# A change to a kernel

A Trainium2 kernel in raw Bass. Each change is traced through the code before it is run; then its result is given, and at the end why.

## The inputs

From the reference program:

~~~python
kernel_name = 'mk_rec_standalone_d1_rec_r8_6dc839'
~~~

The reference program's inputs, by name, type and shape:

~~~text
r_Xi: int32 [2048, 32]
L0_rec_Xv: float32 [2048, 32, 1]
L0_rec_tables: float32 [32, 6250, 64]
L0_rec_Wqkv: float32 [3, 192, 64]
L0_rec_bqkv: float32 [3, 192]
L0_rec_Wo: float32 [3, 64, 64]
L0_rec_bo: float32 [3, 64]
L0_rec_Wr: float32 [64, 64]
L0_rec_br: float32 [64]
L0_rec_gamma: float32 [64]
L0_rec_beta: float32 [64]
L0_rec_Wf: float32 [2048, 1]
L0_rec_bf: float32 [1]
L0_rec_W1: float32 [2048, 1024]
L0_rec_b1: float32 [1024]
L0_rec_W2: float32 [1024, 512]
L0_rec_b2: float32 [512]
L0_rec_Wd: float32 [512, 1]
L0_rec_bd: float32 [1]
~~~

## The kernel

This version passes the check below. Parts that the changes do not touch are left out, as marked.

~~~python
from contextlib import ExitStack
import concourse.bass as bass
from concourse import mybir
F32 = mybir.dt.float32
F32R = mybir.dt.float32r
BF16 = mybir.dt.bfloat16
I32 = mybir.dt.int32
ALU = mybir.AluOpType
ACT = mybir.ActivationFunctionType
AX = mybir.AxisListType
B, F, V, E, H, L = 2048, 32, 6250, 64, 4, 3
HD = E // H
D1, D2 = 1024, 512
P = 128
NJ = B // P
NDG = NJ // 2
PAIRS = 16
TOK = PAIRS * F
NT = B // (2 * PAIRS)
PB = P // PAIRS
PQ = PAIRS // 4
SLOTS = NT * L
INFLIGHT = 8
BODY = INFLIGHT * L
LEAD = 8
AHEAD = 3
XB = 4
TURNS = (SLOTS - LEAD) // BODY
KC = F * E // P
KC2 = D1 // P
EPS = 1e-5
SCALE = 1.0 / float(HD) ** 0.5
VC = E + H
def build(nc, Xi, Xv, tables, WqkvT, bqkv, WoT, bo, WrT, br, gamma, beta, Wf, bf,
          W1, b1, W2, b2, Wd, bd, ident_in, out):
    xT_dram = nc.dram_tensor("xT_scratch", (NT, P, TOK), F32, kind="Internal").ap()
    v_dram = nc.dram_tensor("v_scratch", (2, P, TOK), F32, kind="Internal").ap()
    with ExitStack() as ctx:
        def sb(name, shape, dt=F32, to=ctx):
            return to.enter_context(nc.sbuf_tensor(name, shape, dt))
        def sem(name):
            return ctx.enter_context(nc.semaphore(name))
        bank = [ctx.enter_context(nc.psum_tensor(f"bank{i}", [P, 512], F32)) for i in range(8)]
        C = {
            "ident": sb("ident", [P, P]),
            "dnn": sb("dnn", [P, NJ]),
            "w": sb("w", [P, L, 5 * P]),
            "bq": sb("bq", [P, L]),
            "bk": sb("bk", [P, L]),
            "bqm": sb("bqm", [P, L, 2]),
            "gmask": sb("gmask", [P, 2]),
            "qmask": sb("qmask", [P, 2]),
            "hmask": sb("hmask", [P, H]),
            "gam": sb("gam", [P, 1]),
            "bet": sb("bet", [P, 1]),
            "wf": sb("wf", [P, F]),
            "bfd": sb("bfd", [P, 2]),
            "ones3": sb("ones3", [3, P], BF16),
            "bias3": sb("bias3", [3, L, 3, P], BF16),
            "mhalf": sb("mhalf", [P, 2 * PQ]),
        }
        phase_one(nc, sb, sem, bank, C, xT_dram, Xi, Xv, tables, WqkvT, bqkv, WoT, bo, WrT, br,
                  gamma, beta, Wf, bf, W1, b1, W2, b2, Wd, bd, ident_in)
        phase_two(nc, ctx, sb, sem, bank, C, xT_dram, v_dram, out)
def phase_one(nc, sb, sem, bank, C, xT_dram, Xi, Xv, tables, WqkvT, bqkv, WoT, bo, WrT, br,
              gamma, beta, Wf, bf, W1, b1, W2, b2, Wd, bd, ident_in):
    ident, dnn, w, ones3, bias3 = (C[x] for x in ("ident", "dnn", "w", "ones3", "bias3"))
    with ExitStack() as ph:
        def s1(name, shape, dt=F32):
            return sb(name, shape, dt, ph)
        w1 = s1("w1", [P, KC, D1])
        w2 = s1("w2", [P, KC2, D2])
        wd_b = s1("wd_b", [P, D2])
        bias_m = s1("bias_m", [3, D1 + D2])
        bias_m3 = s1("bias_m3", [3, D1 + D2], BF16)
        bias_a = s1("bias_a", [3, L, 2, P])
        keep = s1("keep", [3, 2])
        bv = s1("bv", [P, L])
        bv3 = s1("bv3", [P, L, 3])
# ... lines 80 to 86 left out
        xt = s1("xt", [P, P, F])
        et = [s1(f"et{g}", [P, KC, P]) for g in range(2)]
        turn = s1("turn", [1, 1])
        h1 = [s1(f"h1_{u}", [P, D1]) for u in range(2)]
# ... lines 91 to 101 left out
        consts_loaded = sem("consts_loaded")
# ... lines 103 to 107 left out
        prep = sem("prep")
        mlp_bias = sem("mlp_bias")
        att_prep = sem("att_prep")
# ... lines 111 to 115 left out
        xt_turned = sem("xt_turned")
        xt_copied = sem("xt_copied")
        xt_stored = sem("xt_stored")
        h1_done = sem("h1_done")
        h1_relu = sem("h1_relu")
# ... lines 121 to 126 left out
        QC, KCOL, VCOL, RC, OC = (i * P for i in range(5))
        block = ph.enter_context(nc.Block())
        def over_steps(eng, step, first, stop):
            for j in range(first, 2):
                step(j, j % 2, j // 2)
            turns = (min(stop, NJ - 1) - 2) // 2
            with eng.Fori(0, turns) as k:
                for g in range(2):
                    step(2 * k + 2 + g, g, k + 1)
            for j in range(2 + 2 * turns, stop):
                step(j, j % 2, j // 2)
        @block.sync
        def _(sp):
            sp.dma_start(xi[:], Xi.rearrange("(p j) f -> p (j f)", j=NJ)).then_inc(xi_loaded, 16)
            sp.dma_start(ident[:], ident_in).then_inc(setup_loaded, 16)
            sp.dma_start(xv[:], Xv.rearrange("(p j) f o -> p (j f o)", j=NJ)).then_inc(setup_loaded, 16)
            sp.dma_start(bias_m[:, 0:D1], b1.partition_broadcast(3)).then_inc(b_loaded, 16)
            sp.dma_start(bias_m[:, D1:D1 + D2], b2.partition_broadcast(3)).then_inc(b_loaded, 16)
            for i in range(W1_PARTS):
                c = slice(i * KC // W1_PARTS, (i + 1) * KC // W1_PARTS)
                sp.dma_start(w1[:, c, :], W1.rearrange("(c p) n -> p c n", p=P)[:, c, :]).then_inc(w1_loaded[i], 16)
            sp.dma_start(w2[:], W2.rearrange("(c p) n -> p c n", p=P)).then_inc(w2_loaded, 16)
            sp.dma_start(wd_b[:], Wd.rearrange("n o -> (n o)").partition_broadcast(P)).then_inc(w2_loaded, 16)
            sp.wait_ge(consts_zeroed, 1)
            for l in range(L):
                for g in range(2):
                    rows = slice(E * g, E * g + E)
                    for col, part_w in ((QC, WqkvT[l, :, 0:E]), (KCOL, WqkvT[l, :, E:2 * E]),
                                        (VCOL, WqkvT[l, :, 2 * E:3 * E]), (RC, WrT), (OC, WoT[l])):
                        sp.dma_start(w[rows, l, col + E * g:col + E * g + E], part_w).then_inc(consts_loaded, 16)
                    with nc.allow_non_contiguous_dma(reason="64 bias values"):
                        for b, at in ((C["bq"], 0), (C["bk"], E), (bv, 2 * E)):
                            sp.dma_start(b[rows, l:l + 1], bqkv[l, at:at + E].rearrange("(e o) -> e o", o=1)
                                         ).then_inc(consts_loaded, 16)
                    sp.dma_start(bias_a[:, l, 0, rows], br.partition_broadcast(3)).then_inc(consts_loaded, 16)
                    sp.dma_start(bias_a[:, l, 1, rows], bo[l].partition_broadcast(3)).then_inc(consts_loaded, 16)
            with nc.allow_non_contiguous_dma(reason="small constants"):
                for g in range(2):
                    rows = slice(E * g, E * g + E)
                    sp.dma_start(C["gam"][rows, :], gamma.rearrange("(e o) -> e o", o=1)).then_inc(consts_loaded, 16)
                    sp.dma_start(C["bet"][rows, :], beta.rearrange("(e o) -> e o", o=1)).then_inc(consts_loaded, 16)
                    sp.dma_start(C["wf"][rows, :], Wf.rearrange("(f e) o -> e (f o)", e=E)).then_inc(consts_loaded, 16)
                sp.dma_start(C["bfd"][:, 0:1], bf.partition_broadcast(P)).then_inc(consts_loaded, 16)
                sp.dma_start(C["bfd"][:, 1:2], bd.partition_broadcast(P)).then_inc(consts_loaded, 16)
            with sp.Fori(0, NDG) as d:
                sp.wait_ge(xt_copied, 8 * d + 8)
                for g in range(2):
                    sp.dma_start(xT_dram[bass.ds(d * PB, PB), E * g:E * g + E].rearrange("t p c -> p t c"),
                                 xt[g:P:2, :, :].rearrange("p (t a) f -> p t (a f)", t=PB)).then_inc(xt_stored, 16)
            sp.wait_ge(xt_stored, 32 * NDG)
        n_consts = 16 * (L * 2 * 10 + 6 + 2)
        @block.gpsimd
        def _(pool):
            pool.iota(base[:], [[V, F]], base=0, channel_multiplier=0).then_inc(base_ready, 1)
            pool.memset(turn[:], 0.0).then_inc(base_ready, 1)
            pool.memset(C["mhalf"][:], -0.5).then_inc(base_ready, 1)
            pool.wait_ge(base_ready, 3)
            pool.wait_ge(idx_all, 4)
            rows = tables.rearrange("f v e -> (f v) e")
            def step(j, g, half):
                if half is not 0:
                    pool.wait_ge(gathered[g], 16 * F * half)
                    pool.wait_ge(scaled, j - 1)
                pool.tensor_copy(idx[g][:], xi[:, bass.ds(j * F, F)] if half is not 0
                                 else xi[:, j * F:j * F + F]).then_inc(idx_cur, 1)
                pool.wait_ge(idx_cur, j + 1)
                pool.tensor_tensor(turn[:], turn[:], turn[:], ALU.mult).then_inc(gather_turn, 1)
                for f in range(F):
                    pool.indirect_dma_start(emb[g][:, f, :], None, rows,
                                            bass.IndirectOffsetOnAxis(idx[g][:, f:f + 1], 0)
                                            ).then_inc(gathered[g], 16)
            over_steps(pool, step, 0, NJ)
        @block.vector
        def _(dve):
# ... lines 201 to 218 left out
            def split(rows, parts, done):
                for i in range(2):
                    dve.tensor_copy(parts, rows).then_inc(done, 1)
                    dve.wait_ge(done, 2 * i + 1)
                    dve.scalar_tensor_tensor(rows, parts, keep[:, i:i + 1], rows, ALU.mult, ALU.add).then_inc(done, 1)
                    dve.wait_ge(done, 2 * i + 2)
                dve.tensor_copy(parts, rows).then_inc(done, 1)
            split(bias_m[:], bias_m3[:], mlp_bias)
            def scale(j, g, half):
                dve.wait_ge(gathered[g], 16 * F * (half + 1))
                if half is not 0:
                    dve.wait_ge(xt_turned, 8 * half)
                xvj = xv[:, bass.ds(j * F, F)] if half is not 0 else xv[:, j * F:j * F + F]
                dve.tensor_tensor(pairs[:, :, :, g], emb[g][:],
                                  xvj.rearrange("p (f o) -> p f o", o=1).to_broadcast([P, F, E]),
                                  ALU.mult).then_inc(scaled, 1)
            def copy_et(j, g, c):
                dve.wait_ge(et_turned, 4 * j + c + 1)
                dve.tensor_copy(et[g][:, 4 * c:4 * c + 4, :],
                                bank[(2, 3, 7, 2)[c]][:, :].rearrange("p (a b) -> p a b", a=4)).then_inc(et_copied, 1)
            def copy_h1t(j, c):
                dve.wait_ge(h1t_turned, 2 * j + c + 1)
                dve.tensor_copy(h1t[:, 4 * c:4 * c + 4, :],
                                bank[(3, 7)[c]][:, :].rearrange("p (a b) -> p a b", a=4)).then_inc(h1t_copied, 1)
            def step(j, g, half):
                more = j is not NJ - 1 and j is not NJ
                if more:
                    scale(j + 1, 1 - g, half + g)
                    for c in range(3):
                        copy_et(j + 1, 1 - g, c)
                if j is not 0:
                    copy_h1t(j - 1, 0)
                if more:
                    copy_et(j + 1, 1 - g, 3)
                if j is not 0:
                    copy_h1t(j - 1, 1)
                    dve.wait_ge(h2_relu, j)
                    dve.tensor_tensor_reduce(h2w[:], h2[:], wd_b[:], 1.0, 0.0, ALU.mult, ALU.add,
                                             logit[:]).then_inc(dnn_done, 1)
                    dve.wait_ge(dnn_done, j)
                    dve.tensor_copy(dnn[:, bass.ds(j - 1, 1)] if not isinstance(j, int) else dnn[:, j - 1:j],
                                    logit[:]).then_inc(dnn_stored, 1)
                    dve.wait_ge(dnn_stored, j)
# ... lines 262 to 266 left out
            gmask, hmask, qmask = C["gmask"], C["hmask"], C["qmask"]
            dve.wait_ge(consts_loaded, n_consts)
            dve.tensor_copy(bv3[:], bv[:].rearrange("p (l o) -> p l o", o=1).to_broadcast([P, L, 3])).then_inc(bv_ready, 1)
            dve.tensor_reduce(gmask[:], ident[:].rearrange("p (g c) -> p g c", g=2), AX.X, ALU.add).then_inc(prep, 1)
            dve.tensor_reduce(hmask[:], ident[:].rearrange("p (g h d) -> p h g d", g=2, h=H), AX.XY, ALU.add).then_inc(prep, 1)
            dve.wait_ge(prep, 5)
            dve.tensor_scalar(qmask[:], gmask[:], SCALE, None, ALU.mult).then_inc(prep, 1)
            dve.wait_ge(prep, 6)
            for g in range(2):
                dve.tensor_scalar(C["bqm"][:, :, g], C["bq"][:], qmask[:, g:g + 1], None, ALU.mult).then_inc(prep, 1)
            dve.wait_ge(bv_done, 1)
            dve.tensor_tensor(bias_a[:, :, 1, :], bias_a[:, :, 1, :],
                              bank[6][0:3, 0:L * P].rearrange("p (l c) -> p l c", l=L), ALU.add).then_inc(prep, 1)
            dve.wait_ge(prep, 9)
            dve.memset(bias3[:, :, 0, :], 0.0).then_inc(prep, 1)
            split(bias_a[:], bias3[:, :, 1:3, :], att_prep)
        @block.scalar
        def _(act):
            def step(j, g, half):
                if j is not NJ:
                    for n in range(2):
                        act.wait_ge(h1_done, 2 * j + n + 1)
                        act.activation(h1[g][:, 512 * n:512 * n + 512], bank[4 + n][:, :],
                                       ACT.Relu).then_inc(h1_relu, 1)
                        if n == 0 and g == 0:
                            if half is not 0:
                                act.wait_ge(xt_stored, 32 * half)
                            for c in range(8):
                                act.wait_ge(xt_turned, 8 * half + c + 1)
                                act.activation(xt[:, :, 4 * c:4 * c + 4].rearrange("p a f -> p f a"),
                                               bank[c % 2][:, :].rearrange("p (f a) -> p f a", f=4),
                                               ACT.Copy).then_inc(xt_copied, 1)
                if j is not 0:
                    act.wait_ge(h2_done, j)
                    if j is not 1:
                        act.wait_ge(dnn_done, j - 1)
                    act.activation(h2[:], bank[6][:, :], ACT.Relu).then_inc(h2_relu, 1)
            over_steps(act, step, 0, NJ + 1)
        @block.tensor
        def _(pe):
            def turn_et(j, g, c):
                for i in range(4):
                    f = 2 * (4 * c + i)
                    last = pe.transpose(bank[(2, 3, 7, 2)[c]][:, P * i:P * i + P],
                                        pairs[:, f:f + 2, :, g].rearrange("p f e -> p (f e)"), ident[:])
                last.then_inc(et_turned, 1)
            def turn_h1(j, g, c):
                for i in range(4):
                    m = 4 * c + i
                    last = pe.transpose(bank[(3, 7)[c]][:, P * i:P * i + P], h1[g][:, P * m:P * m + P], ident[:])
                last.then_inc(h1t_turned, 1)
            def half_h1(j, g, n):
                if j is not 0:
                    pe.wait_ge(h1_relu, 2 * (j - 1) + n + 1)
                cols = slice(512 * n, 512 * n + 512)
                pe.matmul(bank[4 + n][:, :], ones3[:], bias_m3[:, cols], start=True, stop=False)
                for c in range(KC):
                    if j is 0 and n == 0 and c % (KC // W1_PARTS) == 0:
                        pe.wait_ge(w1_loaded[c * W1_PARTS // KC], 16)
                    last = pe.matmul(bank[4 + n][:, :], et[g][:, c, :], w1[:, c, cols],
                                     start=False, stop=(c == KC - 1))
                last.then_inc(h1_done, 1)
            def step(j, g, half):
                more = j is not NJ - 1 and j is not NJ
                if j is not NJ:
                    pe.wait_ge(et_copied, 4 * j + 4)
                    half_h1(j, g, 0)
                if j is not 0 and j is not 1:
                    pe.wait_ge(h1t_copied, 2 * (j - 1))
                if more:
                    pe.wait_ge(scaled, j + 2)
                    for c in range(3):
                        turn_et(j + 1, 1 - g, c)
                if j is not 0:
                    pe.wait_ge(h1_relu, 2 * j)
                    if more:
                        pe.wait_ge(et_copied, 4 * (j + 1) + 2)
                    turn_h1(j - 1, 1 - g, 0)
                if more:
                    pe.wait_ge(et_copied, 4 * (j + 1) + 1)
                    turn_et(j + 1, 1 - g, 3)
                if j is not 0:
                    if more:
                        pe.wait_ge(et_copied, 4 * (j + 1) + 3)
                    turn_h1(j - 1, 1 - g, 1)
                if g == 0 and j is not NJ:
                    for c in range(8):
                        if half is not 0 or c >= 2:
                            pe.wait_ge(xt_copied, 8 * half + c - 1)
                        for i in range(4):
                            last = pe.transpose(bank[c % 2][:, P * i:P * i + P],
                                                pairs[:, 4 * c + i, :, :].rearrange("p e g -> p (e g)"), ident[:])
                        last.then_inc(xt_turned, 1)
                if j is not NJ:
                    half_h1(j, g, 1)
                if j is not 0:
                    if j is not 1:
                        pe.wait_ge(h2_relu, j - 1)
                    else:
                        pe.wait_ge(w2_loaded, 32)
                    pe.matmul(bank[6][:, :], ones3[:], bias_m3[:, D1:D1 + D2], start=True, stop=False)
                    pe.wait_ge(h1t_copied, 2 * j)
                    for c in range(KC2):
                        last = pe.matmul(bank[6][:, :], h1t[:, c, :], w2[:, c, :],
                                         start=False, stop=(c == KC2 - 1))
                    last.then_inc(h2_done, 1)
# ... lines 373 to 380 left out
            pe.wait_ge(bv_ready, 1)
            pe.wait_ge(h2_relu, NJ)
            for l in range(L):
                last = pe.matmul(bank[6][0:3, P * l:P * l + P], bv3[:, l, :], w[:, l, OC:OC + P], start=True, stop=True)
            last.then_inc(bv_done, 1)
def phase_two(nc, ctx, sb, sem, bank, C, xT_dram, v_dram, out):
    QC, KCOL, VCOL, RC, OC = (i * P for i in range(5))
    ident, dnn, w, bk, bqm, gmask, qmask, hmask, gam, bet, wf, bfd, ones3, bias3, mhalf = (
        C[n] for n in "ident dnn w bk bqm gmask qmask hmask gam bet wf bfd ones3 bias3 mhalf".split())
    turn = sb("turn2", [1, 1])
    wh = sb("wh", [P, L, 4 * P], F32R)
    wl = sb("wl", [P, L, 4 * P], F32R)
    x = [sb(f"x{i}", [P, TOK]) for i in range(XB)]
    xh = [sb(f"xh{i}", [P, TOK], F32R) for i in range(XB)]
# ... lines 395 to 402 left out
    vbd = [sb(f"vbd{i}", [P, 4, VC, 2 * PQ]) for i in range(3)]
# ... lines 404 to 409 left out
    on = sb("on", [P, 2 * PQ, E])
# ... lines 411 to 418 left out
    xn = sb("xn", [P, 2 * PQ, E])
    res = sb("res", [P, NJ])
    names = """turn_ready vbd_zeroed vbd_ready
        wh_ready wl_ready xh_ready xl_ready k_done q_done vr_done s_done0 s_done1 pv_done ot_done o_done xt_done
        k_ready q_ready kh_turn kh_ready r_ready v_ready ot_ready x_ready
        max_ready0 max_ready1 s_sub0 s_sub1 exp_done0 exp_done1 pt_turned0 pt_turned1 pt_ready0 pt_ready1
        rden_ready on_ready y_sum_ready y_ready ysum_ready cen_ready sq_ready sqs_ready var_ready
        rstd_ready xn_ready xw_ready z_ready att_done res_step out_stored""".split()
    S = {n: sem(n) for n in names}
# ... lines 428 to 430 left out
    def after(b, k, per=1):
        return (b + 1) * per + BODY * per * k
    def after_of(b, k, per, n):
        return (b // n + 1) * per + BODY // n * per * k
    def loads_of_x(b, k):
        i = b % BODY // XB
        return (b // BODY * (INFLIGHT // XB) + i + 1) * 16 + INFLIGHT // XB * 16 * k
    def over_slots(eng, stages):
        for m in range(LEAD):
            stages(m, 0)
        with eng.Fori(0, TURNS) as k:
            for m in range(LEAD, LEAD + BODY):
                stages(m, k)
        for m in range(LEAD + BODY * TURNS, SLOTS + 6):
            stages(m, 0)
    def over_groups(row, n):
        return row.rearrange("p (o c) -> p o c", o=1).to_broadcast([3, n, TOK // n])
    def live(n):
        return 0 <= n < SLOTS
    block = ctx.enter_context(nc.Block())
    @block.sync
    def _(sp):
        def load_x(b, k):
            i = b % XB
            tile = INFLIGHT * (b // BODY) + b % BODY
            if k is not 0 or b >= XB:
                sp.wait_ge(S["xl_ready"], after(b - XB, k))
            sp.dma_start(x[i][:], xT_dram[bass.ds(INFLIGHT * k + tile, 1)].rearrange("t p c -> (t p) c")
                         if k is not 0 else xT_dram[tile]).then_inc(x_loaded[i], 16)
        def stages(m, k):
            n = m + AHEAD + 1
            if live(n) and n % BODY < INFLIGHT:
                load_x(n, k)
            if live(m - 1):
                n = m - 1
                i = n % 2
                if n < 3:
                    sp.wait_ge(S["vbd_ready"], 1)
                sp.wait_ge(S["v_ready"], after(n, k))
                sp.dma_start(v_dram[i], v[i][:, :, :, :].rearrange("p e g a -> p (e g a)")).then_inc(v_stored[i], 16)
                sp.wait_ge(v_stored[i], after_of(n, k, 16, 2))
                src = v_dram[i].rearrange("(a t) (h c) -> h t a c", a=4, h=H)
                for h in range(H):
                    sp.dma_start(vbd[n % 3][F * h:F * h + F, :, HD * h:HD * h + HD, :].rearrange("t a d c -> t a (d c)"),
                                 src[h]).then_inc(v_loaded[n % 3], 16)
        for b in range(AHEAD + 1):
            load_x(b, 0)
        over_slots(sp, stages)
        sp.wait_ge(S["res_step"], 3)
        sp.dma_start(out.rearrange("(p j) o -> p (j o)", j=NJ), res[:]).then_inc(S["out_stored"], 16)
        sp.wait_ge(S["out_stored"], 16)
    @block.gpsimd
    def _(pool):
        pool.memset(turn[:], 0.0).then_inc(S["turn_ready"], 1)
        pool.wait_ge(S["turn_ready"], 1)
        def stages(m, k):
            if live(m):
                i = m % 2
                pool.wait_ge(S["k_ready"], after(m, k))
                if m >= 2:
                    pool.wait_ge(S["s_done1"], after(m - 2, k))
                pool.tensor_tensor(turn[:], turn[:], turn[:], ALU.mult).then_inc(S["kh_turn"], 1)
                for h in range(H):
                    last = pool.tensor_scalar(kh[i][:, :, h, :], kt[:].rearrange("p (a f) -> p a f", f=F),
                                              hmask[:, h:h + 1], 1.0, ALU.mult, ALU.mult)
                last.then_inc(S["kh_ready"], 1)
            if live(m - 4):
                pool.wait_ge(S["var_ready"], after(m - 4, k))
                pool.tensor_tensor(rstd[:], var[:], mhalf[:], ALU.pow).then_inc(S["rstd_ready"], 1)
        over_slots(pool, stages)
    @block.scalar
    def _(act):
        def copy_x(c, k):
            if c < 0:
                return
            if live(c) and c % BODY < INFLIGHT:
                act.wait_ge(x_loaded[c % XB], loads_of_x(c, k))
                if c >= XB:
                    act.wait_ge(S["vr_done"], after(c - XB, k))
                act.activation(xh[c % XB][:], x[c % XB][:], ACT.Copy).then_inc(S["xh_ready"], 1)
            n = c - INFLIGHT
            if live(n):
                act.wait_ge(S["xt_done"], after(n, k))
                if n % BODY // INFLIGHT == L - 1:
                    act.wait_ge(S["xw_ready"], 1 + INFLIGHT * (n // BODY + k) + n % INFLIGHT)
# ... lines 516 to 521 left out
        def stages(m, k):
            if live(m):
                l = m % BODY // INFLIGHT
                act.wait_ge(S["k_done"], after(m, k))
                if m >= 1:
                    act.wait_ge(S["kh_ready"], after(m - 1, k))
                act.activation(kt[:], bank[1][:, :], ACT.Identity, bias=bk[:, l:l + 1]).then_inc(S["k_ready"], 1)
            if live(m - 2):
                for a in range(2):
                    turned(m - 2, k, a)
            if live(m):
                act.wait_ge(S["q_done"], after(m, k))
                if m >= 2:
                    act.wait_ge(S["s_done1"], after(m - 2, k))
                for g in range(2):
                    last = query(m, g)
                last.then_inc(S["q_ready"], 1)
            if live(m - 4):
                act.wait_ge(S["cen_ready"], after(m - 4, k))
                if m >= 5:
                    act.wait_ge(S["sqs_ready"], after(m - 5, k))
                act.activation(sq[:, :, :], cen[:, :, :], ACT.Square).then_inc(S["sq_ready"], 1)
            copy_x(m + AHEAD, k)
            if live(m):
                act.wait_ge(S["vr_done"], after(m, k))
                if m >= 2:
                    act.wait_ge(v_stored[m % 2], after_of(m - 2, k, 16, 2))
                if m >= 3:
                    act.wait_ge(S["pv_done"], after(m - 3, k))
                for a in range(2):
                    last = act.activation(v[m % 2][:, :, :, 2 * a:2 * a + 2].rearrange("p e g a -> p a g e"),
                                          bank[2 + a][:, :].rearrange("p (a c) -> p a c", a=2)[:, :, 0:P]
                                          .rearrange("p a (g e) -> p a g e", g=2), ACT.Copy)
                last.then_inc(S["v_ready"], 1)
                if m >= 4:
                    act.wait_ge(S["y_sum_ready"], after(m - 4, k))
                for a in range(2):
                    last = act.activation(r[m % 4][:, 2 * a:2 * a + 2, :],
                                          bank[2 + a][:, :].rearrange("p (a c) -> p a c", a=2)[:, :, P:2 * P], ACT.Relu)
                last.then_inc(S["r_ready"], 1)
            if live(m - 1):
                exp(m - 1, k, 0)
            if live(m - 3):
                act.wait_ge(S["ot_done"], after(m - 3, k))
                if m >= 4:
                    act.wait_ge(S["o_done"], after(m - 4, k))
                act.activation(ot[:], bank[0][:, :], ACT.Copy).then_inc(S["ot_ready"], 1)
            if live(m - 1):
                exp(m - 1, k, 1)
        def query(m, g):
            l = m % BODY // INFLIGHT
            return act.activation(qg[m % 2][:, :, g, :], bank[0][:, :].rearrange("p (a f) -> p a f", f=F),
                                  ACT.Identity, bias=bqm[:, l, g:g + 1], scale=qmask[:, g:g + 1])
        def exp(n, k, a):
            act.wait_ge(S[f"s_sub{a}"], after(n, k))
            if n >= 1:
                act.wait_ge(S[f"pt_turned{a}"], after(n - 1, k))
            act.activation(pr[:, a, :], s[:, a, :, :].rearrange("p a b -> p (a b)"), ACT.Exp).then_inc(S[f"exp_done{a}"], 1)
        def turned(n, k, a):
            act.wait_ge(S[f"pt_turned{a}"], after(n, k))
            if n >= 2 and a == 0:
                act.wait_ge(S["pv_done"], after(n - 2, k))
            act.activation(pt[n % 2][:, a, :], bank[4 + a][:, :], ACT.Copy).then_inc(S[f"pt_ready{a}"], 1)
        for c in range(AHEAD):
            copy_x(c, 0)
        over_slots(act, stages)
    @block.vector
    def _(dve):
        dve.tensor_copy(wh[:], w[:, :, 0:4 * P]).then_inc(S["wh_ready"], 1)
        dve.wait_ge(S["wh_ready"], 1)
        dve.tensor_tensor(wl[:], w[:, :, 0:4 * P], wh[:], ALU.subtract).then_inc(S["wl_ready"], 1)
        for i in range(3):
            dve.memset(vbd[i][:, :, :, :], 0.0).then_inc(S["vbd_zeroed"], 1)
        dve.wait_ge(S["vbd_zeroed"], 3)
        for i in range(3):
            for h in range(H):
                last = dve.memset(vbd[i][F * h:F * h + F, :, E + h:E + h + 1, :], 1.0)
        last.then_inc(S["vbd_ready"], 1)
        for i in range(2):
            dve.memset(xf[i][:], 0.0).then_inc(S["xw_ready"], 1)
        dve.memset(rden[:], 0.0).then_inc(S["z_ready"], 1)
        dve.wait_ge(S["z_ready"], 1)
        def scores(a):
            return bank[4 + a][:, :].rearrange("p (a b) -> p a b", b=F)
        def maximum(n, k, a):
            dve.wait_ge(S[f"s_done{a}"], after(n, k))
            if n >= 1:
                dve.wait_ge(S[f"s_sub{a}"], after(n - 1, k))
            dve.tensor_reduce(smax[:, a, :], scores(a), AX.X, ALU.max).then_inc(S[f"max_ready{a}"], 1)
        def subtract(n, k, a):
            dve.wait_ge(S[f"max_ready{a}"], after(n, k))
            if n >= 1:
                dve.wait_ge(S[f"exp_done{a}"], after(n - 1, k))
            dve.tensor_tensor(s[:, a, :, :], scores(a),
                              smax[:, a, :].rearrange("p (a o) -> p a o", o=1).to_broadcast([P, PAIRS, F]),
                              ALU.subtract).then_inc(S[f"s_sub{a}"], 1)
        def logit(n, k):
            t = INFLIGHT * (n // BODY + k) + n % INFLIGHT
            dve.wait_ge(S["x_ready"], after(n, k))
            dve.wait_ge(S["z_ready"], t + 1)
            dve.tensor_tensor(xw[:], xf[n % 2][:], wf[:].rearrange("p (o f) -> p o f", o=1).to_broadcast([P, PAIRS, F]),
                              ALU.mult).then_inc(S["xw_ready"], 1)
            dve.wait_ge(S["xw_ready"], t + 3)
            cols = bass.ds(t * PAIRS, PAIRS) if k is not 0 else slice(t * PAIRS, (t + 1) * PAIRS)
            dve.tensor_reduce(z[:, cols], xw[:], AX.X, ALU.add).then_inc(S["z_ready"], 1)
        def lower_x(c, k):
            if live(c):
                dve.wait_ge(S["xh_ready"], after(c, k))
                if c % BODY >= INFLIGHT:
                    dve.wait_ge(S["x_ready"], after(c - INFLIGHT, k))
                if c >= XB:
                    dve.wait_ge(S["vr_done"], after(c - XB, k))
                dve.tensor_tensor(xl[c % XB][:], x[c % XB][:], xh[c % XB][:], ALU.subtract).then_inc(S["xl_ready"], 1)
        def stages(m, k):
            if live(m - 4):
                n = m - 4
                dve.wait_ge(S["o_done"], after(n, k))
                dve.wait_ge(S["r_ready"], after(n, k))
                dve.tensor_tensor(y[:].rearrange("p a e -> p (a e)"), bank[0][:, :],
                                  r[n % 4][:].rearrange("p a c -> p (a c)"), ALU.add).then_inc(S["y_sum_ready"], 1)
                dve.wait_ge(S["y_sum_ready"], after(n, k))
                dve.tensor_scalar(y[:], y[:], 0.0, None, ALU.max).then_inc(S["y_ready"], 1)
                dve.wait_ge(S["y_ready"], after(n, k))
                dve.tensor_reduce(ysum[:], y[:], AX.X, ALU.add).then_inc(S["ysum_ready"], 1)
                dve.wait_ge(S["ysum_ready"], after(n, k))
                dve.scalar_tensor_tensor(cen[:], ysum[:].rearrange("p (a o) -> p a o", o=1).to_broadcast([P, 2 * PQ, E]),
                                         -1.0 / E, y[:], ALU.mult, ALU.add).then_inc(S["cen_ready"], 1)
            if live(m - 6) and (m - 6) % BODY // INFLIGHT == L - 1:
                logit(m - 6, k)
            if live(m - 4):
                n = m - 4
                dve.wait_ge(S["sq_ready"], after(n, k))
                dve.tensor_reduce(sqs[:], sq[:], AX.X, ALU.add).then_inc(S["sqs_ready"], 1)
                dve.wait_ge(S["sqs_ready"], after(n, k))
                if n >= 1:
                    dve.wait_ge(S["rstd_ready"], after(n - 1, k))
                dve.tensor_scalar(var[:], sqs[:], 1.0 / E, EPS, ALU.mult, ALU.add).then_inc(S["var_ready"], 1)
            lower_x(m + AHEAD, k)
            if live(m - 1):
                for a in range(2):
                    maximum(m - 1, k, a)
                    subtract(m - 1, k, a)
            if live(m - 4):
                n = m - 4
                dve.wait_ge(S["rstd_ready"], after(n, k))
                if n >= 1:
                    dve.wait_ge(S["xt_done"], after(n - 1, k))
                dve.tensor_tensor(xn[:], cen[:], rstd[:].rearrange("p (a o) -> p a o", o=1).to_broadcast([P, 2 * PQ, E]),
                                  ALU.mult).then_inc(S["xn_ready"], 1)
            if live(m - 2):
                n = m - 2
                dve.wait_ge(S["pv_done"], after(n, k))
                if n >= 1:
                    dve.wait_ge(S["ot_done"], after(n - 1, k))
                for a in range(2):
                    last = dve.reciprocal(rden[:, PQ * a:PQ * a + PQ, :],
                                          bank[6 + a][:, 0:4 * VC].rearrange("p (a c) -> p a c", a=4)[:, :, E:VC])
                last.then_inc(S["rden_ready"], 1)
                dve.wait_ge(S["rden_ready"], after(n, k))
                for a in range(2):
                    last = dve.tensor_tensor(
                        on[:, PQ * a:PQ * a + PQ, :].rearrange("p a (h d) -> p a h d", h=H),
                        bank[6 + a][:, 0:4 * VC].rearrange("p (a c) -> p a c", a=4)[:, :, 0:E]
                        .rearrange("p a (h d) -> p a h d", h=H),
                        rden[:, PQ * a:PQ * a + PQ, :].rearrange("p a (h o) -> p a h o", o=1).to_broadcast([P, PQ, H, HD]),
                        ALU.mult)
                last.then_inc(S["on_ready"], 1)
        for c in range(AHEAD):
            lower_x(c, 0)
        over_slots(dve, stages)
        dve.wait_ge(S["att_done"], 1)
        dve.tensor_tensor(res[:], bank[2][:, 0:NJ], dnn[:], ALU.add).then_inc(S["res_step"], 1)
        for i in range(2):
            dve.wait_ge(S["res_step"], i + 1)
            dve.tensor_scalar(res[:], res[:], bfd[:, i:i + 1], None, ALU.add).then_inc(S["res_step"], 1)
    @block.tensor
    def _(pe):
        def projection(out, col, l, i):
            pe.matmul(out, wh[:, l, col:col + P], xh[i][:], start=True, stop=False)
            pe.matmul(out, wl[:, l, col:col + P], xh[i][:], start=False, stop=False)
            return pe.matmul(out, wh[:, l, col:col + P], xl[i][:], start=False, stop=True)
        def stages(m, k):
            if live(m):
                l = m % BODY // INFLIGHT
                i = m % XB
                pe.wait_ge(S["xh_ready"], after(m, k))
                pe.wait_ge(S["xl_ready"], after(m, k))
                if m >= 6:
# ... lines 710 to 720 left out
            if live(m):
                if m >= 4:
                    pe.wait_ge(S["y_sum_ready"], after(m - 4, k))
                elif m >= 1:
                    pe.wait_ge(S["q_ready"], after(m - 1, k))
                projection(bank[0][:, :], QC, l, i).then_inc(S["q_done"], 1)
            if live(m - 5):
                n = m - 5
# ... lines 729 to 733 left out
                for a in range(PQ):
                    last = pe.transpose(bank[1][:, P * a:P * a + P], xn[:, 2 * a:2 * a + 2, :], ident[:])
                last.then_inc(S["xt_done"], 1)
            if live(m):
                if m >= 1:
                    pe.wait_ge(S["r_ready"], after(m - 1, k))
                for half in range(2):
                    out = bank[2 + half]
                    pe.matmul(out[:, :], ones3[:], over_groups(bias3[:, l, 0:2, :].rearrange("p a c -> p (a c)"), 2),
                              start=True, stop=False)
                    for a in range(2):
                        cols = slice(256 * a, 256 * a + 256)
                        toks = slice(P * (2 * half + a), P * (2 * half + a) + P)
                        pe.matmul(out[:, cols], xh[i][:, toks], wh[:, l, VCOL:VCOL + 2 * P], start=False, stop=False)
                        pe.matmul(out[:, cols], xh[i][:, toks], wl[:, l, VCOL:VCOL + 2 * P], start=False, stop=False)
                        last = pe.matmul(out[:, cols], xl[i][:, toks], wh[:, l, VCOL:VCOL + 2 * P],
                                         start=False, stop=(a == 1))
                last.then_inc(S["vr_done"], 1)
            if live(m - 1):
                n = m - 1
# ... lines 754 to 773 left out
            if live(m - 2):
# ... lines 775 to 780 left out
                for a in range(PQ):
                    for p4 in range(4):
                        pair = 4 * a + p4
                        for g in range(2):
                            c = VC * (2 * (a % 2) + g)
                            i = 2 * pair + g
                            last = pe.matmul(bank[6 + a // 2][F * p4:F * p4 + F, c:c + VC],
                                             pt[n % 2][:, i // 16, F * (i % 16):F * (i % 16) + F],
                                             vbd[n % 3][:, p4, :, PQ * g + a], start=True, stop=True)
                last.then_inc(S["pv_done"], 1)
            if live(m - 3):
                n = m - 3
                ln = n % BODY // INFLIGHT
                pe.wait_ge(S["ot_ready"], after(n, k))
                pe.matmul(bank[0][:, :], ones3[:], over_groups(bias3[:, ln, 2, :], PQ), start=True, stop=False)
                for a in range(PQ):
                    last = pe.matmul(bank[0][:, P * a:P * a + P], ot[:, P * a:P * a + P], w[:, ln, OC:OC + P],
                                     start=False, stop=(a == PQ - 1))
                last.then_inc(S["o_done"], 1)
        pe.wait_ge(S["wl_ready"], 1)
        over_slots(pe, stages)
        pe.wait_ge(S["z_ready"], NT + 1)
# ... lines 803 to 805 left out
def kernel(**inputs):
# ... lines 807 to 809 left out
    def n(name):
        return np.asarray(inputs["L0_rec_" + name])
# ... lines 812 to 825 left out
    args = [nc.dram_tensor(f"in_{k}", a.shape, mybir.dt.from_np(a.dtype), kind="ExternalInput").ap()
            for k, a in arrays.items()]
    args.append(nc.dram_tensor("out_y", (B, 1), F32, kind="ExternalOutput").ap())
# ... lines 829 to 832 left out
~~~

## The check

Each version is built for the chip and then run in the instruction-level simulator with its race detector on. The run must end, and the outputs must be finite and agree with the reference within bounds. A version can fail by a data race, a semaphore race, a deadlock, NaN or inf, wrong values, a read of memory that it has not written, or a refusal by the build. The simulator fills memory that was never written with NaN and refuses most reads of bytes that still belong to an earlier tile.

## Change 1, to the kernel above

~~~diff
--- before.py
+++ after.py
@@ -56,7 +56,8 @@
             "wf": sb("wf", [P, F]),
             "bfd": sb("bfd", [P, 2]),
             "ones3": sb("ones3", [3, P], BF16),
-            "bias3": sb("bias3", [3, L, 3, P], BF16),
+            "bias3": sb("bias3", [3, L, P], BF16),
+            "br_b": sb("br_b", [P, P]),
             "mhalf": sb("mhalf", [P, 2 * PQ]),
         }
         phase_one(nc, sb, sem, bank, C, xT_dram, Xi, Xv, tables, WqkvT, bqkv, WoT, bo, WrT, br,
@@ -73,7 +74,7 @@
         wd_b = s1("wd_b", [P, D2])
         bias_m = s1("bias_m", [3, D1 + D2])
         bias_m3 = s1("bias_m3", [3, D1 + D2], BF16)
-        bias_a = s1("bias_a", [3, L, 2, P])
+        bias_o = s1("bias_o", [3, L, P])
         keep = s1("keep", [3, 2])
         bv = s1("bv", [P, L])
         bv3 = s1("bv3", [P, L, 3])
@@ -158,12 +159,12 @@
                         for b, at in ((C["bq"], 0), (C["bk"], E), (bv, 2 * E)):
                             sp.dma_start(b[rows, l:l + 1], bqkv[l, at:at + E].rearrange("(e o) -> e o", o=1)
                                          ).then_inc(consts_loaded, 16)
-                    sp.dma_start(bias_a[:, l, 0, rows], br.partition_broadcast(3)).then_inc(consts_loaded, 16)
-                    sp.dma_start(bias_a[:, l, 1, rows], bo[l].partition_broadcast(3)).then_inc(consts_loaded, 16)
+                    sp.dma_start(bias_o[:, l, rows], bo[l].partition_broadcast(3)).then_inc(consts_loaded, 16)
             with nc.allow_non_contiguous_dma(reason="small constants"):
                 for g in range(2):
                     rows = slice(E * g, E * g + E)
                     sp.dma_start(C["gam"][rows, :], gamma.rearrange("(e o) -> e o", o=1)).then_inc(consts_loaded, 16)
+                    sp.dma_start(C["br_b"][:, rows], br.partition_broadcast(P)).then_inc(consts_loaded, 16)
                     sp.dma_start(C["bet"][rows, :], beta.rearrange("(e o) -> e o", o=1)).then_inc(consts_loaded, 16)
                     sp.dma_start(C["wf"][rows, :], Wf.rearrange("(f e) o -> e (f o)", e=E)).then_inc(consts_loaded, 16)
                 sp.dma_start(C["bfd"][:, 0:1], bf.partition_broadcast(P)).then_inc(consts_loaded, 16)
@@ -174,7 +175,7 @@
                     sp.dma_start(xT_dram[bass.ds(d * PB, PB), E * g:E * g + E].rearrange("t p c -> p t c"),
                                  xt[g:P:2, :, :].rearrange("p (t a) f -> p t (a f)", t=PB)).then_inc(xt_stored, 16)
             sp.wait_ge(xt_stored, 32 * NDG)
-        n_consts = 16 * (L * 2 * 10 + 6 + 2)
+        n_consts = 16 * (L * 2 * 9 + 8 + 2)
         @block.gpsimd
         def _(pool):
             pool.iota(base[:], [[V, F]], base=0, channel_multiplier=0).then_inc(base_ready, 1)
@@ -275,27 +276,31 @@
             for g in range(2):
                 dve.tensor_scalar(C["bqm"][:, :, g], C["bq"][:], qmask[:, g:g + 1], None, ALU.mult).then_inc(prep, 1)
             dve.wait_ge(bv_done, 1)
-            dve.tensor_tensor(bias_a[:, :, 1, :], bias_a[:, :, 1, :],
+            dve.tensor_tensor(bias_o[:], bias_o[:],
                               bank[6][0:3, 0:L * P].rearrange("p (l c) -> p l c", l=L), ALU.add).then_inc(prep, 1)
             dve.wait_ge(prep, 9)
-            dve.memset(bias3[:, :, 0, :], 0.0).then_inc(prep, 1)
-            split(bias_a[:], bias3[:, :, 1:3, :], att_prep)
+            split(bias_o[:], bias3[:], att_prep)
         @block.scalar
         def _(act):
+            def relu_h1(j, g, n):
+                act.wait_ge(h1_done, 2 * j + n + 1)
+                act.activation(h1[g][:, 512 * n:512 * n + 512], bank[4 + n][:, :],
+                               ACT.Relu).then_inc(h1_relu, 1)
             def step(j, g, half):
                 if j is not NJ:
-                    for n in range(2):
-                        act.wait_ge(h1_done, 2 * j + n + 1)
-                        act.activation(h1[g][:, 512 * n:512 * n + 512], bank[4 + n][:, :],
-                                       ACT.Relu).then_inc(h1_relu, 1)
-                        if n == 0 and g == 0:
-                            if half is not 0:
-                                act.wait_ge(xt_stored, 32 * half)
-                            for c in range(8):
-                                act.wait_ge(xt_turned, 8 * half + c + 1)
-                                act.activation(xt[:, :, 4 * c:4 * c + 4].rearrange("p a f -> p f a"),
-                                               bank[c % 2][:, :].rearrange("p (f a) -> p f a", f=4),
-                                               ACT.Copy).then_inc(xt_copied, 1)
+                    relu_h1(j, g, 0)
+                    if j is 0:
+                        relu_h1(j, g, 1)
+                    if g == 0:
+                        if half is not 0:
+                            act.wait_ge(xt_stored, 32 * half)
+                        for c in range(8):
+                            act.wait_ge(xt_turned, 8 * half + c + 1)
+                            act.activation(xt[:, :, 4 * c:4 * c + 4].rearrange("p a f -> p f a"),
+                                           bank[c % 2][:, :].rearrange("p (f a) -> p f a", f=4),
+                                           ACT.Copy).then_inc(xt_copied, 1)
+                    if j is not 0:
+                        relu_h1(j, g, 1)
                 if j is not 0:
                     act.wait_ge(h2_done, j)
                     if j is not 1:
@@ -331,6 +336,8 @@
                 if j is not NJ:
                     pe.wait_ge(et_copied, 4 * j + 4)
                     half_h1(j, g, 0)
+                if j is 0:
+                    half_h1(j, g, 1)
                 if j is not 0 and j is not 1:
                     pe.wait_ge(h1t_copied, 2 * (j - 1))
                 if more:
@@ -357,7 +364,7 @@
                             last = pe.transpose(bank[c % 2][:, P * i:P * i + P],
                                                 pairs[:, 4 * c + i, :, :].rearrange("p e g -> p (e g)"), ident[:])
                         last.then_inc(xt_turned, 1)
-                if j is not NJ:
+                if j is not NJ and j is not 0:
                     half_h1(j, g, 1)
                 if j is not 0:
                     if j is not 1:
@@ -385,8 +392,8 @@
             last.then_inc(bv_done, 1)
 def phase_two(nc, ctx, sb, sem, bank, C, xT_dram, v_dram, out):
     QC, KCOL, VCOL, RC, OC = (i * P for i in range(5))
-    ident, dnn, w, bk, bqm, gmask, qmask, hmask, gam, bet, wf, bfd, ones3, bias3, mhalf = (
-        C[n] for n in "ident dnn w bk bqm gmask qmask hmask gam bet wf bfd ones3 bias3 mhalf".split())
+    ident, dnn, w, bk, bqm, gmask, qmask, hmask, gam, bet, wf, bfd, ones3, bias3, br_b, mhalf = (
+        C[n] for n in "ident dnn w bk bqm gmask qmask hmask gam bet wf bfd ones3 bias3 br_b mhalf".split())
     turn = sb("turn2", [1, 1])
     wh = sb("wh", [P, L, 4 * P], F32R)
     wl = sb("wl", [P, L, 4 * P], F32R)
@@ -419,7 +426,7 @@
     xn = sb("xn", [P, 2 * PQ, E])
     res = sb("res", [P, NJ])
     names = """turn_ready vbd_zeroed vbd_ready
-        wh_ready wl_ready xh_ready xl_ready k_done q_done vr_done s_done0 s_done1 pv_done ot_done o_done xt_done
+        rb_ready wh_ready wl_ready xh_ready xl_ready k_done q_done vr_done s_done0 s_done1 pv_done ot_done o_done xt_done
         k_ready q_ready kh_turn kh_ready r_ready v_ready ot_ready x_ready
         max_ready0 max_ready1 s_sub0 s_sub1 exp_done0 exp_done1 pt_turned0 pt_turned1 pt_ready0 pt_ready1
         rden_ready on_ready y_sum_ready y_ready ysum_ready cen_ready sq_ready sqs_ready var_ready
@@ -483,6 +490,8 @@
     def _(pool):
         pool.memset(turn[:], 0.0).then_inc(S["turn_ready"], 1)
         pool.wait_ge(S["turn_ready"], 1)
+        for i in range(3):
+            pool.memset(vbd[i][:, :, :, :], 0.0).then_inc(S["vbd_zeroed"], 1)
         def stages(m, k):
             if live(m):
                 i = m % 2
@@ -497,6 +506,11 @@
             if live(m - 4):
                 pool.wait_ge(S["var_ready"], after(m - 4, k))
                 pool.tensor_tensor(rstd[:], var[:], mhalf[:], ALU.pow).then_inc(S["rstd_ready"], 1)
+            if live(m):
+                pool.wait_ge(S["r_ready"], after(m, k))
+                pool.tensor_tensor(r[m % 4][:], r[m % 4][:],
+                                   br_b[:].rearrange("p (o c) -> p o c", o=1).to_broadcast([P, PQ, P]),
+                                   ALU.add).then_inc(S["rb_ready"], 1)
         over_slots(pool, stages)
     @block.scalar
     def _(act):
@@ -557,16 +571,15 @@
                     act.wait_ge(S["y_sum_ready"], after(m - 4, k))
                 for a in range(2):
                     last = act.activation(r[m % 4][:, 2 * a:2 * a + 2, :],
-                                          bank[2 + a][:, :].rearrange("p (a c) -> p a c", a=2)[:, :, P:2 * P], ACT.Relu)
+                                          bank[2 + a][:, :].rearrange("p (a c) -> p a c", a=2)[:, :, P:2 * P], ACT.Copy)
                 last.then_inc(S["r_ready"], 1)
-            if live(m - 1):
-                exp(m - 1, k, 0)
             if live(m - 3):
                 act.wait_ge(S["ot_done"], after(m - 3, k))
                 if m >= 4:
                     act.wait_ge(S["o_done"], after(m - 4, k))
                 act.activation(ot[:], bank[0][:, :], ACT.Copy).then_inc(S["ot_ready"], 1)
             if live(m - 1):
+                exp(m - 1, k, 0)
                 exp(m - 1, k, 1)
         def query(m, g):
             l = m % BODY // INFLIGHT
@@ -590,13 +603,6 @@
         dve.tensor_copy(wh[:], w[:, :, 0:4 * P]).then_inc(S["wh_ready"], 1)
         dve.wait_ge(S["wh_ready"], 1)
         dve.tensor_tensor(wl[:], w[:, :, 0:4 * P], wh[:], ALU.subtract).then_inc(S["wl_ready"], 1)
-        for i in range(3):
-            dve.memset(vbd[i][:, :, :, :], 0.0).then_inc(S["vbd_zeroed"], 1)
-        dve.wait_ge(S["vbd_zeroed"], 3)
-        for i in range(3):
-            for h in range(H):
-                last = dve.memset(vbd[i][F * h:F * h + F, :, E + h:E + h + 1, :], 1.0)
-        last.then_inc(S["vbd_ready"], 1)
         for i in range(2):
             dve.memset(xf[i][:], 0.0).then_inc(S["xw_ready"], 1)
         dve.memset(rden[:], 0.0).then_inc(S["z_ready"], 1)
@@ -636,9 +642,9 @@
             if live(m - 4):
                 n = m - 4
                 dve.wait_ge(S["o_done"], after(n, k))
-                dve.wait_ge(S["r_ready"], after(n, k))
-                dve.tensor_tensor(y[:].rearrange("p a e -> p (a e)"), bank[0][:, :],
-                                  r[n % 4][:].rearrange("p a c -> p (a c)"), ALU.add).then_inc(S["y_sum_ready"], 1)
+                dve.wait_ge(S["rb_ready"], after(n, k))
+                dve.scalar_tensor_tensor(y[:].rearrange("p a e -> p (a e)"), r[n % 4][:].rearrange("p a c -> p (a c)"),
+                                         0.0, bank[0][:, :], ALU.max, ALU.add).then_inc(S["y_sum_ready"], 1)
                 dve.wait_ge(S["y_sum_ready"], after(n, k))
                 dve.tensor_scalar(y[:], y[:], 0.0, None, ALU.max).then_inc(S["y_ready"], 1)
                 dve.wait_ge(S["y_ready"], after(n, k))
@@ -688,6 +694,11 @@
                 last.then_inc(S["on_ready"], 1)
         for c in range(AHEAD):
             lower_x(c, 0)
+        dve.wait_ge(S["vbd_zeroed"], 3)
+        for i in range(3):
+            for h in range(H):
+                last = dve.memset(vbd[i][F * h:F * h + F, :, E + h:E + h + 1, :], 1.0)
+        last.then_inc(S["vbd_ready"], 1)
         over_slots(dve, stages)
         dve.wait_ge(S["att_done"], 1)
         dve.tensor_tensor(res[:], bank[2][:, 0:NJ], dnn[:], ALU.add).then_inc(S["res_step"], 1)
@@ -739,15 +750,13 @@
                     pe.wait_ge(S["r_ready"], after(m - 1, k))
                 for half in range(2):
                     out = bank[2 + half]
-                    pe.matmul(out[:, :], ones3[:], over_groups(bias3[:, l, 0:2, :].rearrange("p a c -> p (a c)"), 2),
-                              start=True, stop=False)
                     for a in range(2):
                         cols = slice(256 * a, 256 * a + 256)
                         toks = slice(P * (2 * half + a), P * (2 * half + a) + P)
-                        pe.matmul(out[:, cols], xh[i][:, toks], wh[:, l, VCOL:VCOL + 2 * P], start=False, stop=False)
+                        pe.matmul(out[:, cols], xh[i][:, toks], wh[:, l, VCOL:VCOL + 2 * P], start=True, stop=False)
                         pe.matmul(out[:, cols], xh[i][:, toks], wl[:, l, VCOL:VCOL + 2 * P], start=False, stop=False)
                         last = pe.matmul(out[:, cols], xl[i][:, toks], wh[:, l, VCOL:VCOL + 2 * P],
-                                         start=False, stop=(a == 1))
+                                         start=False, stop=True)
                 last.then_inc(S["vr_done"], 1)
             if live(m - 1):
                 n = m - 1
@@ -792,7 +801,7 @@
                 n = m - 3
                 ln = n % BODY // INFLIGHT
                 pe.wait_ge(S["ot_ready"], after(n, k))
-                pe.matmul(bank[0][:, :], ones3[:], over_groups(bias3[:, ln, 2, :], PQ), start=True, stop=False)
+                pe.matmul(bank[0][:, :], ones3[:], over_groups(bias3[:, ln, :], PQ), start=True, stop=False)
                 for a in range(PQ):
                     last = pe.matmul(bank[0][:, P * a:P * a + P], ot[:, P * a:P * a + P], w[:, ln, OC:OC + P],
                                      start=False, stop=(a == PQ - 1))
~~~

### Trace

1. The hunks in order.
   - `bias3` shrinks to [3, L, P]; `br_b` [P, P] F32 is new.
   - `bias_a` becomes `bias_o` [3, L, P].
   - SP drops the `br` rows and adds two `br_b` loads; `n_consts` changes.
   - The DVE bias add and `split` use `bias_o`; a memset that incremented `prep` goes.
   - ACT in phase one: `relu_h1` helper, reordered for j = 0. PE: `half_h1(0, g, 1)` moves early.
   - Phase two: `br_b` unpacked, semaphore `rb_ready` added.
   - Pool: three `vbd` memsets, and an in-place add on `r[m % 4]`.
   - ACT: `r` is copied instead of Relu'd; `exp(m-1, k, 0)` moves after `ot`.
   - DVE: `vbd` zeroing leaves, ones memsets come after the `lower_x` prologue; the y sum becomes `scalar_tensor_tensor` and waits on `rb_ready`.
   - PE: the bias matmul into banks 2 and 3 goes, and `start=True` is set per column half; the bank 0 bias reads `bias3[:, ln, :]`.

2. Space. `bias3` falls from 2304 to 768 bytes per partition and `br_b` adds 512, so the persistent set shrinks by 1024. `bias_o` halves `bias_a`. No growth to add up.

3. Constant count. Per (l, g): 5 weights, 3 biases, 1 `bias_o` = 9, times 6 = 54. Per g: gam, br_b, bet, wf = 4, so 8. Then bf and bd. Total 64 × 16 = 1024, and `n_consts = 16 * (L * 2 * 9 + 8 + 2)` = 16 × 64. The DVE wait covers every load.

4. `prep`. Values: wait 5, qmask makes 6, two bqm make 8, the bias add makes 9, `dve.wait_ge(prep, 9)`. The removed memset made 10; no printed line waits for 10. `split` then reads `bias_o` after its add is complete. Shapes [3, L, P] match on both sides, and its waits are 1, 2, 3, 4 on `att_prep` as before. Some setup lines of this phase are left out; every printed use of `bias_a` is renamed.

5. PE phase one, j = 0. Is `et[0]` or `w1` read too early? `et_copied` ≥ 4 precedes both halves, and half 0 waits on each `w1_loaded[i]`; half 1 follows on the same queue. Bank 5 has no earlier tenant in printed code. `h1_done` reaches 1 then 2. ACT step 0: `relu_h1(0,0,0)` waits 1, `relu_h1(0,0,1)` waits 2, then the eight xt copies wait `xt_turned` 1..8. PE produces those after both halves, needing from ACT only `xt_copied` from c = 2 (value 1 at c = 2). No cycle.
   Step 1: `half_h1(1, 1, 0)` waits `h1_relu` 1, `turn_h1(0)` waits 2, half 1 waits 2. ACT then gives 3 and 4. Step 2 and the Fori trips have non-zero j, so the order is relu 0, xt copies, relu 1, as before. At j = 15, g = 1: both relus. At j = NJ neither side runs. Every half is issued exactly once.

6. `et[0]` overwrite: `copy_et(2, 0, c)` follows `et_turned` from PE step 1, issued after both halves of j = 0. The Trainium skill's PSUM page says matmuls start and complete in program order, so this is ordered.

7. Banks 2 and 3: can a = 1 with `start=True` spoil a = 0? The PSUM page says the flag clears has_written bits over the bank, not the data. The a = 0 group (xh·wh, xh·wl, xl·wh) ends before a = 1 starts and receives no more. Columns 0–255 keep their sums; a = 1 overwrites 256–511, then accumulates. All 512 columns are written. The dropped bias was zero in the v part and `br` in the r part, so v is unchanged. PE still waits `r_ready` for m-1, and ACT reads v and r before that increment.

8. The r values. Before: relu(xW + br) + o. Now ACT copies xW, Pool adds `br_b`, DVE computes (r max 0.0) + bank 0. Same function. Columns E·g+e of `br_b` hold br[e], matching the block-diagonal RC columns, broadcast over PQ. `br` is common to the layers in the old loads too. The DVE instruction has one PSUM input, `bank[0]`, and an SBUF output: legal. Pool touches only SBUF, since `r` comes from `r[m % 4]`, whose declaration is left out but which Pool, ACT and DVE use as [P, PQ, P].

9. Races on `r`. Slot 0: ACT writes r[0], `r_ready` 1; Pool waits `after(0)` = 1, adds, `rb_ready` 1; DVE at stage 4 waits `rb_ready` 1, then `y_sum_ready` 1; ACT slot 4 waits `y_sum_ready` 1 before rewriting r[0]. Middle, m = 20, k = 3: `after(20, 3)` = 21 + 72 = 93, with 93 increments made by slot 92. Last: slots 176..191 with k = 0; DVE at m = 195 waits 192, and Pool's `live(m)` gives exactly 192. The add reads and writes the same partitions, so no Q7 core reads another's data.
   `br_b` is loaded in phase one under the counted wait, before the phase's Block closes, as `bk` and `gam` are.

10. Deadlock through Pool? Pool stage m: kh(m), rstd(m-4), rb(m). rb(m) needs `r_ready`(m) from ACT stage m. Before r(m), ACT needs `kh_ready`(m-1), `cen_ready`(m-4), `y_sum_ready`(m-4). `cen` needs `rb_ready`(m-4), from Pool stage m-4. Pool's rstd(m-4) needs var, which needs sq(m-4), ahead of r(m) on ACT. kh(m+1) now sits behind rb(m), but it waits on `k_ready`(m+1), which ACT issues after r(m) anyway. No new cycle.

11. ACT order: `exp(m-1, k, 0)` now follows a wait on `ot_done`(m-3). Would PE withhold `ot_done`(m-3) until `exp_done0`(m-1)? The PE lines with the pt and ot transposes are left out. The printed side: ACT waits `pt_turned`(m-2) between K and Q of stage m, which fits pt(m-2) being turned early in stage m, so PE stage m would need nothing from exp(m-1). `on_ready`(m-3) comes from DVE stage m-1. Of the exps, DVE's subtracts for m-1 need only `exp_done`(m-2). No printed wait closes a cycle, though this stays the least visible place.

12. `vbd`. Pool zeroes three tiles (`vbd_zeroed` 3) before its stages; DVE waits 3, writes the ones, increments `vbd_ready`. SP waits `vbd_ready` for n < 3 before loading into `vbd`, and PV needs those loads. DVE first runs `lower_x(0..2)`, needing `xh_ready` 1..3 from ACT's prologue, which needs only loads SP issues before its stages. No engine there waits for `vbd_ready`. Ones start at partitions 0, 32, 64, 96, in DVE FIFO order.

13. Bank 0 bias: `over_groups(bias3[:, ln, :], PQ)` is [3, 4, 128] = 512 columns, start=True, layer `ln`. It matches `split`'s output.

14. Weighing: no printed fault. The riskiest new access is Pool's in-place add on `r[m % 4]`, closed by `dve.wait_ge(S["rb_ready"], after(n, k))` together with ACT's `y_sum_ready` wait. The remaining doubt is the moved exp against unseen PE order. The forecast is a pass.

Verdict before the run: it passes the check (chance of passing: 88 in 100).

### Result

The version passed the check.

## Why change 1 passed

A near version failed with a data race:

~~~text
RaceCondition: Serialization hazard (Pool instruction with Q7 core 0 writing SBUF partitions 32-47 then Pool instruction with Q7 core 2 writing SBUF partitions 32-47): the earlier instruction is Pool instruction #566 and engine Pool is only synchronized with Pool instructions through #556 when the current instruction issues; two Q7 cores both reading, or both writing, the same 16 SBUF partitions at the same time can corrupt data and hang the Pool engine (seen on trn2 hardware). Make the Pool engine wait for the earlier instruction's completion before it issues the current one.
Earlier instruction:
[cut]
~~~

From that version to this one:

~~~diff
--- before.py
+++ after.py
@@ -493,9 +493,4 @@
         for i in range(3):
             pool.memset(vbd[i][:, :, :, :], 0.0).then_inc(S["vbd_zeroed"], 1)
-        pool.wait_ge(S["vbd_zeroed"], 3)
-        for i in range(3):
-            for h in range(H):
-                last = pool.memset(vbd[i][F * h:F * h + F, :, E + h:E + h + 1, :], 1.0)
-        last.then_inc(S["vbd_ready"], 1)
         def stages(m, k):
             if live(m):
@@ -700,4 +695,9 @@
         for c in range(AHEAD):
             lower_x(c, 0)
+        dve.wait_ge(S["vbd_zeroed"], 3)
+        for i in range(3):
+            for h in range(H):
+                last = dve.memset(vbd[i][F * h:F * h + F, :, E + h:E + h + 1, :], 1.0)
+        last.then_inc(S["vbd_ready"], 1)
         over_slots(dve, stages)
         dve.wait_ge(S["att_done"], 1)
~~~

The riskiest placement is the setting of ones in `vbd`. The change moves its zeroing to Pool, and the ones memsets cover `vbd[i][F * h:F * h + F, ...]`, with start partitions 0, 32, 64 and 96. The passing version issues them as `last = dve.memset(...)`, so no Q7 core takes part. `dve.wait_ge(S["vbd_zeroed"], 3)` orders them after Pool's three zero fills.

The near version issued them with `pool.memset`. The rule comes from the message: two Q7 cores must not both write the same 16 SBUF partitions at once. Cores count from the operand's start, so the memset at partition 32 has core 0 writing 32-47. A Pool instruction starting at partition 0 over 128 partitions has core 2 writing 32-47.

The message names exactly these cores. The pair is likely an h = 1 ones memset and the first `kh` `pool.tensor_scalar`. The zero fills before it were waited for with `pool.wait_ge(S["vbd_zeroed"], 3)`; nothing made Pool wait for the ones. Different tensors do not help, because the hazard is by partitions. The Trainium skill's GPSIMD page agrees that consecutive Pool instructions are no barrier between cores.

In the passing version the three zero fills, `turn`, `kh`, `rstd` and the `r` add all start at partition 0 (all-partition or `[1, 1]` operands), so each core keeps its partitions.

On a chip. No chip run of this version is shown, and a pass in the simulator leaves that open.

The trace in hindsight. The forecast was right. Step 12 came nearest: it noted starts 0, 32, 64 and 96 "in DVE FIFO order" and the wait for 3, but did not ask what those starts would mean on Pool. Step 9 applied a same-core argument only to the `r` add, and step 14 ranked that add as the main risk, so the real one was closed without being named.

Step 11 rested on left-out PE lines and inferred their order from `pt_turned`; step 12 leaned on the left-out lines before PV. The pass settles, for the simulator, that the moved `exp` closes no cycle. Recounts hold: 64 constant loads make 1024, slot 92 gives 93, and the last wait is 192.

To carry over. When memsets move onto Pool, list each Pool operand's start partition and range: neighbours with different starts and overlapping ranges can put different Q7 cores on the same 16 partitions, even in different tensors, unless Pool waits for the earlier one's completion.
